# A change to a kernel

A Trainium2 kernel in raw Bass. Each change is traced through the code before it is run; then its result is given, and at the end why.

## The inputs

From the reference program:

~~~python
kernel_name = 'mk_flamingo_gated_d1_seqx_r4_6d3a7f'
~~~

The reference program's inputs, by name, type and shape:

~~~text
x: float32 [16, 128, 256]
ctx_1024: float32 [16, 128, 256]
g_xattn: float32 [1]
g_ffn: float32 [1]
L0_xattn_Wq: float32 [256, 256]
L0_xattn_Wk: float32 [256, 256]
L0_xattn_Wv: float32 [256, 256]
L0_xattn_Wo: float32 [256, 256]
L0_ffn_w1: float32 [1024, 256]
L0_ffn_conv_w: float32 [1024, 1, 3]
L0_ffn_conv_b: float32 [1024]
L0_ffn_w2: float32 [256, 1024]
~~~

## The kernel

This version passes the check below.

~~~python
from contextlib import ExitStack
import concourse.bass as bass
from concourse import mybir
F32 = mybir.dt.float32
F32R = mybir.dt.float32r
BF16 = mybir.dt.bfloat16
ALU = mybir.AluOpType
ACT = mybir.ActivationFunctionType
AX = mybir.AxisListType
P = 128
NB = 16
D = 256
KD = D // P
NH = 16
DH = D // NH
HID = 1024
NC_ = HID // P
NG = 4
GH = NH // NG
ROW = P // NG
VW = DH + 1
AVW = P
SB = 4
GT = SB * P
NGRP = NB // SB
F_LAG = SB + 2
F_STEP = NC_ // SB
EPS_LN = 1e-5
EPS_Q = 1e-5
QMAX = 127.0
WARM = 14
PIECES = 4
ROUND = 12582912.0
def wait(eng, sem, value):
    if isinstance(value, int) and value <= 0:
        return
    eng.wait_ge(sem, value)
def apart(eng, passed):
    eng.sem_inc(passed, 1)
def build(nc, x, ctxT, wqT, wkT, wvT, woT, w1T, w2T, cwb, gates, out):
    with ExitStack() as stack:
        def sb(name, shape, dt=F32):
            return stack.enter_context(nc.sbuf_tensor(name, shape, dt))
        def ps(name, cols):
            return stack.enter_context(nc.psum_tensor(name, [P, cols], F32))
        def sem(name):
            return stack.enter_context(nc.semaphore(name))
        ident = sb("ident", [P, P])
        ident16 = sb("ident16", [P, P], BF16)
        ones = sb("ones", [P, P])
        head_mask = sb("head_mask", [P, 2])
        shift_row = sb("shift_row", [P, 2])
        minus_half = sb("minus_half", [P, 1])
        minus_round = sb("minus_round", [P, 1])
        plus_round = sb("plus_round", [P, 1])
        wq = sb("wq", [P, KD * D])
        wk = sb("wk", [P, KD * D])
        wv = sb("wv", [P, KD * D])
        wo = sb("wo", [P, KD * D])
        w1f = sb("w1f", [P, KD * HID])
        w2f = sb("w2f", [P, NC_ * D])
        w1q = sb("w1q", [P, KD * HID], BF16)
        w2q = sb("w2q", [P, NC_ * D], BF16)
        conv = sb("conv", [P, 4 * NC_])
        gate_row = sb("gate_row", [1, 2])
        gate = sb("gate", [P, 2])
        abs_sum = sb("abs_sum", [P, 2])
        w_mean = sb("w_mean", [P, 2])
        w_scale = sb("w_scale", [P, 2])
        w_deq = sb("w_deq", [P, 2])
        xin = [sb(f"xin{i}", [P, D]) for i in range(2)]
        cin = [sb(f"cin{i}", [P, KD * P]) for i in range(2)]
        xres = sb("xres", [P, NB * D])
        stats1 = sb("stats1", [P, 6])
        mv1 = sb("mv1", [P, 2])
        var1 = sb("var1", [P, 1])
        rstd1 = sb("rstd1", [P, 1])
        xn = [sb(f"xn{i}", [P, D]) for i in range(2)]
        xnT = sb("xnT", [P, KD * P])
        QT = [sb(f"QT{i}", [P, KD * P]) for i in range(2)]
        KT = [sb(f"KT{i}", [P, KD * 2 * P]) for i in range(2)]
        Qs = sb("Qs", [P, KD * 2 * P])
        QTr = sb("QTr", [P, KD * P], F32R)
        KTr = sb("KTr", [P, KD * 2 * P], F32R)
        V = [sb(f"V{i}", [P, (NH - 1) * VW + AVW]) for i in range(2)]
        smax = sb("smax", [P, NH])
        negmax = sb("negmax", [P, KD * 2 * P])
        prob = [sb(f"prob{g}", [P, GH * P]) for g in range(NG)]
        rden = sb("rden", [P, NH])
        att = sb("att", [P, D])
        attT = sb("attT", [P, KD * P])
        stats2 = sb("stats2", [P, 6])
        mv2 = sb("mv2", [P, 2])
        var2 = sb("var2", [P, 1])
        rstd2 = sb("rstd2", [P, 1])
        xn2 = sb("xn2", [P, D])
        qa = sb("qa", [P, 4])
        xq = sb("xq", [P, D], BF16)
        deq_diag = sb("deq_diag", [P, P])
        xqT = sb("xqT", [P, KD * NB * P], BF16)
        deq = sb("deq", [P, NB * P])
        hid = [sb(f"hid{i}", [P, GT]) for i in range(2)]
        y = sb("y", [P, NGRP * NC_ * GT])
        z = [sb(f"z{i}", [P, HID]) for i in range(2)]
        zmax = [sb(f"zmax{i}", [P, 4]) for i in range(2)]
        zdeq = [sb(f"zdeq{i}", [P, 1]) for i in range(SB)]
        zq = [sb(f"zq{i}", [P, HID]) for i in range(2)]
        zqT = [sb(f"zqT{i}", [P, HID], BF16) for i in range(2)]
        ps_max2 = ps("ps_max2", 1024)
        ps_max = [ps_max2[:, 0:512], ps_max2[:, 512:1024]]
        ps_score = ps("ps_score", 1024)
        ps_proj = ps("ps_proj", 1024)
        ps_av = ps("ps_av", 512)
        ps_h = ps("ps_h", 512)
        ps_k, ps_v = ps_proj[:, 0:256], ps_proj[:, 256:512]
        ps_xT, ps_q = ps_proj[:, 512:768], ps_proj[:, 768:1024]
        ps_maxT = ps_score[:, 0:KD * 2 * P]
        shared = [ps_proj[:, 512:1024], ps_h[:, :]]
        ps_aT, ps_o = [b[:, 0:256] for b in shared], [b[:, 256:512] for b in shared]
        ps_xqT, ps_deq = [b[:, 0:128].bitcast(BF16) for b in shared], [b[:, 256:384] for b in shared]
        ps_setup = ps_proj[:, 0:4]
        ps_z, ps_zq = [ps_score, ps_max2], ps_proj
        ps_f = ps_av[:, 0:D]
        ident_zero, ident_done, ident16_done, const_done = (
            sem("ident_zero"), sem("ident_done"), sem("ident16_done"), sem("const_done"))
        shift_row_done, negmax_zero, v_ones = sem("shift_row_done"), sem("negmax_zero"), sem("v_ones")
        x_in = [sem(f"x_in{i}") for i in range(2)]
        c_in = [sem(f"c_in{i}") for i in range(2)]
        wk_in, wv_in, wq_in, wo_in = sem("wk_in"), sem("wv_in"), sem("wq_in"), sem("wo_in")
        small_in, gate_in, xres_in, w1_in, w2_in = (
            sem("small_in"), sem("gate_in"), sem("xres_in"), sem("w1_in"), sem("w2_in"))
        abs_done, sums_ready, gate_ready, gate_done = (
            sem("abs_done"), sem("sums_ready"), sem("gate_ready"), sem("gate_done"))
        mean_done, scale_done, deq_done, wq1_step, wq2_step = (
            sem("mean_done"), sem("scale_done"), sem("deq_done"), sem("wq1_step"), sem("wq2_step"))
        st1_done, mv1_done, var1_done, rstd1_done, xn_done = (
            sem("st1_done"), sem("mv1_done"), sem("var1_done"), sem("rstd1_done"), sem("xn_done"))
        xT_ready, xT_done, kv_ready, k_done, v_done, q_ready, q_done = (
            sem("xT_ready"), sem("xT_done"), sem("kv_ready"), sem("k_done"), sem("v_done"), sem("q_ready"), sem("q_done"))
        kr_done, qr_done, max_ready, max_done, neg_done, mT_ready, shift_done = (
            sem("kr_done"), sem("qr_done"), sem("max_ready"), sem("max_done"),
            sem("neg_done"), sem("mT_ready"), sem("shift_done"))
        score_ready, exp_done, av_ready, rden_done, att_done, aT_ready, aT_done, o_ready = (
            sem("score_ready"), sem("exp_done"), sem("av_ready"), sem("rden_done"), sem("att_done"),
            sem("aT_ready"), sem("aT_done"), sem("o_ready"))
        x1_done, st2_done, mv2_done, var2_done, rstd2_done, xn2_done, qa_step, round_done = (
            sem("x1_done"), sem("st2_done"), sem("mv2_done"), sem("var2_done"), sem("rstd2_done"),
            sem("xn2_done"), sem("qa_step"), sem("round_done"))
        diag_done, xq_ready, xq_done = sem("diag_done"), sem("xq_ready"), sem("xq_done")
        h_ready, raw_done, hid_done, tap1_done, tap0_done, conv_done, z_done = (
            sem("h_ready"), sem("raw_done"), sem("hid_done"), sem("tap1_done"), sem("tap0_done"), sem("conv_done"), sem("z_done"))
        zT_ready, zmax_step, zs_done, zdeq_done, zq_done, zqT_ready, zqT_done, f_ready, res_done = (
            sem("zT_ready"), sem("zmax_step"), sem("zs_done"), sem("zdeq_done"), sem("zq_done"),
            sem("zqT_ready"), sem("zqT_done"), sem("f_ready"), sem("res_done"))
        w1q_done, w2q_done, zqT_half = sem("w1q_done"), sem("w2q_done"), sem("zqT_half")
        gp_passed, dve_passed, act_passed = sem("gp_passed"), sem("dve_passed"), sem("act_passed")
        stored, const_ones, mask_done = sem("stored"), sem("const_ones"), sem("mask_done")
        block = stack.enter_context(nc.Block())
        def late_tiles(j, k):
            first = (None, (0, 1), (2, 4), (5, 7))[j]
            return () if first is None else range(first[k], (first + ((2, 5, 8)[j - 1],))[k + 1])
        def loads(b, p):
            return 8 * (b - p) + 16
        @block.sync
        def _(sp):
            def load_x(b, p):
                wait(sp, xn_done, b - 1)
                sp.dma_start(xin[p][:, :], x[bass.ds(b * P, P), :]).then_inc(x_in[p], 16)
            def load_c(b, p):
                wait(sp, kv_ready, b - 1)
                sp.dma_start(cin[p][:, :], ctxT[bass.ds(b * P, P), :]).then_inc(c_in[p], 16)
            tiled = "(k p) n -> p k n"
            def load_w(dst, src, k, done):
                sp.dma_start(dst[:, :].rearrange("p (k n) -> p k n", k=k), src.rearrange(tiled, p=P)).then_inc(done, 16)
            load_x(0, 0)
            load_c(0, 0)
            load_w(wk, wkT, KD, wk_in)
            load_w(wv, wvT, KD, wv_in)
            load_w(wq, wqT, KD, wq_in)
            load_x(1, 1)
            load_c(1, 1)
            sp.dma_start(gate_row[:, :], gates).then_inc(gate_in, 16)
            load_w(w1f, w1T, KD, w1_in)
            load_x(2, 0)
            load_w(w2f, w2T, NC_, w2_in)
            load_w(wo, woT, KD, wo_in)
            load_c(2, 0)
            load_x(3, 1)
            sp.dma_start(conv[:, :], cwb).then_inc(small_in, 16)
            sp.dma_start(xres[:, :].rearrange("p (b n) -> p b n", b=NB),
                         x.rearrange("(b p) n -> p b n", p=P)).then_inc(xres_in, 16)
            load_c(3, 1)
            with sp.Fori(4, NB - 1, 2) as i:
                for p in range(2):
                    load_x(i + p, p)
                    load_c(i + p, p)
            with sp.Fori(0, NB) as v:
                sp.wait_ge(res_done, v + 1)
                sp.dma_start(out[bass.ds(v * P, P), :], xres[:, bass.ds(v * D, D)]).then_inc(stored, 16)
            sp.wait_ge(stored, 16 * NB)
        @block.gpsimd
        def _(gp):
            gp.memset(ident[:, :], 0.0).then_inc(ident_zero, 1)
            gp.memset(minus_half[:, :], -0.5).then_inc(const_done, 1)
            gp.memset(minus_round[:, :], -ROUND).then_inc(const_done, 1)
            gp.memset(plus_round[:, :], ROUND).then_inc(const_done, 1)
            gp.wait_ge(ident_zero, 1)
            gp.affine_select(out=ident[:, :], in_=ident[:, :], compare_op=ALU.not_equal, fill=1.0, base=0,
                             pattern=[[-1, P]], channel_multiplier=1).then_inc(ident_done, 1)
            gp.wait_ge(const_done, 1)
            def inv_std(b, mv, var, rstd, mv_done, var_done, rstd_done):
                gp.wait_ge(mv_done, b + 1)
                apart(gp, gp_passed)
                gp.tensor_scalar(var[:, :], mv[:, 1:2], EPS_LN, None, ALU.add).then_inc(var_done, 1)
                gp.wait_ge(var_done, b + 1)
                gp.tensor_tensor(rstd[:, :], var[:, :], minus_half[:, :], ALU.pow).then_inc(rstd_done, 1)
            def inv_std1(b):
                inv_std(b, mv1, var1, rstd1, mv1_done, var1_done, rstd1_done)
            def inv_std2(b):
                inv_std(b, mv2, var2, rstd2, mv2_done, var2_done, rstd2_done)
            def dequantise(G, c):
                gp.wait_ge(raw_done, NC_ * G + c + 2)
                gp.wait_ge(conv_done, NC_ * G + c + 1)
                apart(gp, gp_passed)
                gp.tensor_tensor(hid[c % 2][:, :], y[:, bass.ds((G * NC_ + c) * GT, GT)], deq[:, bass.ds(G * GT, GT)],
                                 ALU.mult).then_inc(hid_done, 1)
            def step(b, ln=True, c=True, tiles=()):
                if ln:
                    inv_std1(b + 2)
                for tile in tiles[:F_STEP]:
                    dequantise(*tile)
                if c:
                    inv_std2(b - 1)
                for tile in tiles[F_STEP:]:
                    dequantise(*tile)
            inv_std1(0)
            inv_std1(1)
            step(0, c=False)
            for b in range(1, F_LAG):
                step(b)
            with gp.Fori(0, NGRP - 2) as G:
                for q in range(SB):
                    step(SB * G + F_LAG + q, tiles=[(G, F_STEP * q + i) for i in range(F_STEP)])
            for q in range(2):
                step(NB - 2 + q, ln=False, tiles=[(NGRP - 2, 2 * F_STEP * q + i) for i in range(2 * F_STEP)])
            inv_std2(NB - 1)
            for c in range(NC_):
                dequantise(NGRP - 1, c)
        @block.tensor
        def _(pe):
            def x_transpose(b, p):
                pe.wait_ge(xn_done, b + 1)
                wait(pe, q_done, b)
                wait(pe, x1_done, b - 2)
                wait(pe, xq_done, b - 3)
                for t in range(KD):
                    mm = pe.transpose(ps_xT[:, t * P:(t + 1) * P], xn[p][:, t * P:(t + 1) * P], ident[:, :])
                mm.then_inc(xT_ready, 1)
            def project_k(b, p):
                pe.wait_ge(c_in[p], loads(b, p))
                wait(pe, v_done, b)
                for t in range(KD):
                    for k in range(KD):
                        pe.matmul(ps_k[:, t * P:(t + 1) * P], wk[:, k * D + t * P:k * D + (t + 1) * P],
                                  cin[p][:, k * P:(k + 1) * P], start=(k == 0), stop=(k == KD - 1))
            def project_v(b, p):
                for k in range(KD):
                    mm = pe.matmul(ps_v, cin[p][:, k * P:(k + 1) * P], wv[:, k * D:(k + 1) * D],
                                   start=(k == 0), stop=(k == KD - 1))
                mm.then_inc(kv_ready, 1)
            def project_q(b):
                pe.wait_ge(xT_done, b + 1)
                for t in range(KD):
                    for k in range(KD):
                        mm = pe.matmul(ps_q[:, t * P:(t + 1) * P], wq[:, k * D + t * P:k * D + (t + 1) * P],
                                       xnT[:, k * P:(k + 1) * P], start=(k == 0), stop=(k == KD - 1))
                mm.then_inc(q_ready, 1)
            def row_scores(b, g):
                pe.wait_ge(kr_done, b + 1)
                pe.wait_ge(qr_done, b + 1)
                wait(pe, max_done, NG * b + g - 1)
                rows = slice(g * ROW, (g + 1) * ROW)
                for t in range(KD):
                    mm = pe.matmul(ps_max[g % 2][:, t * 2 * P:(t + 1) * 2 * P], QTr[rows, t * P:(t + 1) * P],
                                   KTr[rows, t * 2 * P:(t + 1) * 2 * P], start=True, stop=True)
                mm.then_inc(max_ready, 1)
            def max_transpose(b):
                pe.wait_ge(neg_done, b + 1)
                wait(pe, exp_done, NG * b - 1)
                for j in range(KD * 2):
                    mm = pe.transpose(ps_maxT[:, j * P:(j + 1) * P], negmax[:, j * P:(j + 1) * P], ident[:, :])
                mm.then_inc(mT_ready, 1)
            def scores(b, p, g):
                pe.wait_ge(k_done, b + 1)
                pe.wait_ge(shift_done, b + 1)
                wait(pe, exp_done, NG * b + g - 1)
                rows = slice(g * ROW, (g + 1) * ROW)
                for j in range(GH):
                    mm = pe.matmul(ps_score[:, (g % 2) * 512 + j * P:(g % 2) * 512 + (j + 1) * P],
                                   KT[p][rows, j * P:(j + 1) * P], Qs[rows, j * P:(j + 1) * P], start=True, stop=True)
                mm.then_inc(score_ready, 1)
            def weigh(b, p, g):
                pe.wait_ge(exp_done, NG * b + g + 1)
                if g == 0:
                    pe.wait_ge(v_done, b + 1)
                    wait(pe, att_done, b)
                for j in range(GH):
                    h = GH * g + j
                    mm = pe.matmul(ps_av[:, h * VW:h * VW + AVW], prob[g][:, j * P:(j + 1) * P],
                                   V[p][:, h * VW:h * VW + AVW], start=True, stop=True)
                mm.then_inc(av_ready, 1)
            def att_transpose(b, late=0):
                pe.wait_ge(att_done, b + 1)
                if late:
                    pe.wait_ge(raw_done, 1 + NC_ * (NGRP - 1))
                elif isinstance(b, int) and b + 3 > NB:
                    pe.wait_ge(xq_done, b - 1)
                else:
                    pe.wait_ge(q_done, b + 3)
                for t in range(KD):
                    mm = pe.transpose(ps_aT[late][:, t * P:(t + 1) * P], att[:, t * P:(t + 1) * P], ident[:, :])
                mm.then_inc(aT_ready, 1)
            def project_out(b, late=0):
                pe.wait_ge(aT_done, b + 1)
                for t in range(KD):
                    mm = pe.matmul(ps_o[late], attT[:, t * P:(t + 1) * P], wo[:, t * D:(t + 1) * D],
                                   start=(t == 0), stop=(t == KD - 1))
                mm.then_inc(o_ready, 1)
            def int_transpose(b, late=0):
                pe.wait_ge(diag_done, b + 1)
                pe.wait_ge(x1_done, min(b + 2, NB) if isinstance(b, int) else b + 2)
                if late:
                    wait(pe, xq_done, b)
                for k in range(KD):
                    pe.transpose(ps_xqT[late][:, k * P:(k + 1) * P], xq[:, k * P:(k + 1) * P], ident16[:, :])
                pe.matmul(ps_deq[late], ones[:, :], deq_diag[:, :], start=True, stop=True).then_inc(xq_ready, 1)
            def step(b, p, a=True, proj=True, c=True, d=True, extra=lambda k: None):
                n, np_ = b + 1, 1 - p
                if a and proj:
                    x_transpose(n, np_)
                    project_k(n, np_)
                    project_v(n, np_)
                max_transpose(b)
                extra(0)
                if a and proj:
                    project_q(n)
                scores(b, p, 0)
                if c:
                    att_transpose(b - 1)
                scores(b, p, 1)
                weigh(b, p, 0)
                if a:
                    row_scores(n, 0)
                if c:
                    project_out(b - 1)
                extra(1)
                scores(b, p, 2)
                weigh(b, p, 1)
                if a:
                    row_scores(n, 1)
                extra(2)
                scores(b, p, 3)
                if d:
                    int_transpose(b - 2)
                weigh(b, p, 2)
                if a:
                    row_scores(n, 2)
                extra(3)
                if a:
                    row_scores(n, 3)
                weigh(b, p, 3)
            def hidden(G, c):
                pe.wait_ge(raw_done, 1 + NC_ * G + c)
                pe.wait_ge(xq_done, SB * (G + 1))
                for k in range(KD):
                    mm = pe.matmul(ps_h[:, :], w1q[:, k * HID + c * P:k * HID + (c + 1) * P],
                                   xqT[:, bass.ds(k * NB * P + G * GT, GT)],
                                   start=(k == 0), stop=(k == KD - 1))
                mm.then_inc(h_ready, 1)
            def tiles(G, quarter, n=F_STEP):
                def place(k):
                    for i in range(n):
                        if i == k:
                            hidden(G, n * quarter + i)
                return place
            pe.wait_ge(ident_done, 1)
            for i in range(WARM):
                pe.matmul(ps_av[:, 0:P], ident[:, :], ident[:, :], start=True, stop=True)
            x_transpose(0, 0)
            pe.wait_ge(wk_in, 16)
            project_k(0, 0)
            pe.wait_ge(wv_in, 16)
            project_v(0, 0)
            pe.wait_ge(wq_in, 16)
            project_q(0)
            project_k(1, 1)
            x_transpose(1, 1)
            row_scores(0, 0)
            project_v(1, 1)
            row_scores(0, 1)
            project_q(1)
            row_scores(0, 2)
            row_scores(0, 3)
            pe.wait_ge(gate_in, 16)
            pe.wait_ge(const_ones, 1)
            pe.wait_ge(v_done, 2)
            pe.matmul(ps_setup[:, 0:2], ones[0:1, :], gate_row[:, :], start=True, stop=True)
            pe.wait_ge(abs_done, 1)
            pe.matmul(ps_setup[:, 2:4], ones[:, :], abs_sum[:, :], start=True, stop=True).then_inc(sums_ready, 1)
            pe.wait_ge(ident16_done, 1)
            pe.wait_ge(v_ones, 2)
            step(0, 0, proj=False, c=False, d=False)
            pe.wait_ge(wo_in, 16)
            pe.wait_ge(gate_done, 1)
            pe.wait_ge(mean_done, 1)
            step(1, 1, d=False)
            for b in range(2, F_LAG):
                step(b, b % 2)
            pe.wait_ge(w1q_done, PIECES)
            with pe.Fori(0, NGRP - 2) as G:
                for q in range(SB):
                    step(SB * G + F_LAG + q, q % 2, extra=tiles(G, q))
            for q in range(2):
                step(NB - 2 + q, q, a=(q == 0), extra=tiles(NGRP - 2, q, 2 * F_STEP))
            def z_transpose(G, j):
                pe.wait_ge(z_done, SB * G + j + 1)
                for c in range(NC_):
                    mm = pe.transpose(ps_z[j % 2][:, c * P:(c + 1) * P], z[j % 2][:, c * P:(c + 1) * P], ident[:, :])
                mm.then_inc(zT_ready, 1)
            def zq_transpose(G, j):
                pe.wait_ge(zq_done, SB * G + j + 1)
                for c in range(NC_):
                    mm = pe.transpose(ps_zq[:, c * P:(c + 1) * P], zq[j % 2][:, c * P:(c + 1) * P], ident[:, :])
                mm.then_inc(zqT_ready, 1)
            def project_down(v, j):
                wait(pe, res_done, v)
                pe.wait_ge(zqT_done, v + 1)
                pe.wait_ge(zqT_half, v + 1)
                for c in range(NC_):
                    mm = pe.matmul(ps_f, zqT[j % 2][:, c * P:(c + 1) * P], w2q[:, c * D:(c + 1) * D],
                                   start=(c == 0), stop=(c == NC_ - 1))
                mm.then_inc(f_ready, 1)
            def slots(G, first=False, last=False, extra=lambda j, k: None):
                for j in range(SB):
                    if j + 1 < SB:
                        z_transpose(G, j + 1)
                    elif not last:
                        z_transpose(G + 1, 0)
                    extra(j, 0)
                    if j > 0 or not first:
                        project_down(SB * G + j - 1, (j - 1) % 2)
                    extra(j, 1)
                    zq_transpose(G, j)
            def last_work(j, k):
                if (j, k) == (1, 0):
                    int_transpose(NB - 1, 1)
                for c in late_tiles(j, k):
                    hidden(NGRP - 1, c)
            att_transpose(NB - 1, 1)
            project_out(NB - 1, 1)
            pe.wait_ge(xq_done, NB - 2)
            pe.wait_ge(w2q_done, PIECES)
            z_transpose(0, 0)
            int_transpose(NB - 2, 1)
            slots(0, first=True, extra=last_work)
            with pe.Fori(1, NGRP - 1) as G:
                slots(G)
            slots(NGRP - 1, last=True)
            project_down(NB - 1, 1)
        @block.scalar
        def _(act):
            def x_copy(b):
                act.wait_ge(xT_ready, b + 1)
                act.activation(xnT[:, :], ps_xT, ACT.Copy).then_inc(xT_done, 1)
            def k_copy(b, p):
                act.wait_ge(kv_ready, b + 1)
                wait(act, score_ready, NG * (b - 1))
                for dst, bias, done in ((KT[p], shift_row, k_done), (KTr, None, kr_done)):
                    if dst is KTr:
                        wait(act, max_ready, NG * b)
                    for e in range(2):
                        ac = act.activation(dst[:, :].rearrange("p (t e k) -> p t e k", t=KD, e=2)[:, :, e, :],
                                            ps_k.rearrange("p (t k) -> p t k", t=KD),
                                            ACT.Identity if bias is not None else ACT.Copy,
                                            bias=bias[:, e:e + 1] if bias is not None else 0.0,
                                            scale=head_mask[:, e:e + 1])
                    ac.then_inc(done, 1)
            def v_copy(b, p):
                wait(act, av_ready, NG * (b - 1))
                act.activation(V[p][:, 0:NH * VW].rearrange("p (h w) -> p h w", w=VW)[:, :, 0:DH],
                               ps_v.rearrange("p (h w) -> p h w", w=DH), ACT.Copy).then_inc(v_done, 1)
            def q_copy(b, p):
                act.wait_ge(q_ready, b + 1)
                wait(act, shift_done, b - 1)
                act.activation(QTr[:, :], ps_q, ACT.Copy).then_inc(qr_done, 1)
                act.activation(QT[p][:, :], ps_q, ACT.Copy).then_inc(q_done, 1)
            def exponent(b, g):
                act.wait_ge(score_ready, NG * b + g + 1)
                wait(act, av_ready, NG * (b - 1) + g + 1)
                act.activation(prob[g][:, :], ps_score[:, (g % 2) * 512:(g % 2 + 1) * 512], ACT.Exp,
                               scale=DH ** -0.5).then_inc(exp_done, 1)
            def att_copy(b, late=0):
                act.wait_ge(aT_ready, b + 1)
                wait(act, o_ready, b)
                act.activation(attT[:, :], ps_aT[late], ACT.Copy).then_inc(aT_done, 1)
            def int_copy(b, late=0):
                act.wait_ge(xq_ready, b + 1)
                apart(act, act_passed)
                act.activation(xqT[:, :].rearrange("p (k n) -> p k n", n=NB * P)[:, :, bass.ds(b * P, P)],
                               ps_xqT[late].rearrange("p (k n) -> p k n", n=P), ACT.Copy)
                act.activation(deq[:, bass.ds(b * P, P)], ps_deq[late], ACT.Copy).then_inc(xq_done, 1)
            def step(b, p, a=True, proj=True, c=True, d=True, extra=lambda k: None):
                n, np_ = b + 1, 1 - p
                if a and proj:
                    x_copy(n)
                    k_copy(n, np_)
                    q_copy(n, np_)
                extra(0)
                exponent(b, 0)
                if a and proj:
                    v_copy(n, np_)
                if c:
                    att_copy(b - 1)
                exponent(b, 1)
                extra(1)
                exponent(b, 2)
                extra(2)
                exponent(b, 3)
                if d:
                    int_copy(b - 2)
                extra(3)
                extra(4)
            def raw_copy(G, c):
                act.wait_ge(h_ready, NC_ * G + c + 1)
                apart(act, act_passed)
                act.activation(y[:, bass.ds((G * NC_ + c) * GT, GT)], ps_h[:, :], ACT.Copy).then_inc(raw_done, 1)
            def middle_tap(G, c):
                act.wait_ge(hid_done, NC_ * G + c + 1)
                apart(act, act_passed)
                act.activation(y[:, bass.ds((G * NC_ + c) * GT, GT)], hid[c % 2][:, :], ACT.Identity,
                               bias=conv[:, 4 * c + 3:4 * c + 4],
                               scale=conv[:, 4 * c + 1:4 * c + 2]).then_inc(tap1_done, 1)
            def tiles(G, quarter, n=F_STEP):
                def place(k):
                    if 0 < k <= n and (n == F_STEP or quarter == 0 or k < n):
                        middle_tap(G, n * quarter + k - 1)
                    if k < n:
                        raw_copy(G, n * quarter + k)
                return place
            x_copy(0)
            act.wait_ge(mask_done, 1)
            act.wait_ge(v_ones, 2)
            act.wait_ge(shift_row_done, 1)
            k_copy(0, 0)
            v_copy(0, 0)
            q_copy(0, 0)
            act.wait_ge(w1_in, 16)
            act.activation(y[:, 0:KD * HID], w1f[:, :], ACT.Abs, accum_out=abs_sum[:, 0:1])
            x_copy(1)
            k_copy(1, 1)
            v_copy(1, 1)
            q_copy(1, 1)
            act.wait_ge(w2_in, 16)
            act.activation(y[:, KD * HID:2 * KD * HID], w2f[:, :], ACT.Abs,
                           accum_out=abs_sum[:, 1:2]).then_inc(abs_done, 1)
            act.wait_ge(sums_ready, 1)
            act.activation(gate[:, :], ps_setup[:, 0:2], ACT.Tanh).then_inc(gate_done, 1)
            step(0, 0, proj=False, c=False, d=False)
            step(1, 1, d=False)
            for b in range(2, F_LAG):
                step(b, b % 2)
            act.wait_ge(small_in, 16)
            with act.Fori(0, NGRP - 2) as G:
                for q in range(SB):
                    step(SB * G + F_LAG + q, q % 2, extra=tiles(G, q))
            for q in range(2):
                step(NB - 2 + q, q, a=(q == 0), extra=tiles(NGRP - 2, q, 2 * F_STEP))
            def silu(G, j):
                act.wait_ge(conv_done, NC_ * (G + 1) + 2)
                apart(act, act_passed)
                act.activation(z[j % 2][:, :].rearrange("p (c n) -> p c n", n=P),
                               y[:, bass.ds(G * NC_ * GT, NC_ * GT)].rearrange("p (c s n) -> p s c n", c=NC_, n=P)[:, j],
                               ACT.Silu).then_inc(z_done, 1)
            def quantise(G, j):
                act.wait_ge(zs_done, SB * G + j + 1)
                act.activation(zq[j % 2][:, :], ps_z[j % 2][:, :], ACT.Identity, bias=plus_round[:, :],
                               scale=zmax[j % 2][:, 2:3]).then_inc(zq_done, 1)
            def quantised_copy(G, j):
                act.wait_ge(zqT_ready, SB * G + j + 1)
                act.activation(zqT[j % 2][:, 0:HID // 2], ps_zq[:, 0:HID // 2], ACT.Identity,
                               bias=minus_round[:, :]).then_inc(zqT_done, 1)
            def slots(G, last=False, extra=lambda j, k: None):
                for j in range(SB):
                    extra(j, 0)
                    quantise(G, j)
                    extra(j, 1)
                    if j + 2 < SB:
                        silu(G, j + 2)
                    elif not last:
                        silu(G + 1, j + 2 - SB)
                    quantised_copy(G, j)
            def last_work(j, k):
                if (j, k) == (1, 0):
                    int_copy(NB - 1, 1)
                for c in late_tiles(j, k):
                    raw_copy(NGRP - 1, c)
                    if c > 0:
                        middle_tap(NGRP - 1, c - 1)
                if (j, k) == (SB - 1, 1):
                    middle_tap(NGRP - 1, NC_ - 1)
            att_copy(NB - 1, 1)
            silu(0, 0)
            middle_tap(NGRP - 2, NC_ - 1)
            silu(0, 1)
            int_copy(NB - 2, 1)
            act.wait_ge(const_done, 3)
            slots(0, extra=last_work)
            with act.Fori(1, NGRP - 1) as G:
                slots(G)
            slots(NGRP - 1, last=True)
        @block.vector
        def _(dve):
            def at(b):
                return xres[:, bass.ds(b * D, D)]
            def norm_stats1(b, p):
                dve.wait_ge(x_in[p], loads(b, p))
                dve.bn_stats(stats1[:, :], xin[p][:, :]).then_inc(st1_done, 1)
                dve.wait_ge(st1_done, b + 1)
                apart(dve, dve_passed)
                dve.bn_aggr(mv1[:, :], stats1[:, :]).then_inc(mv1_done, 1)
            def norm1(b, p):
                dve.wait_ge(rstd1_done, b + 1)
                wait(dve, xT_ready, b - 1)
                dve.tensor_scalar(xn[p][:, :], xin[p][:, :], mv1[:, 0:1], rstd1[:, :],
                                  ALU.subtract, ALU.mult).then_inc(xn_done, 1)
            def row_max(b, g):
                dve.wait_ge(max_ready, NG * b + g + 1)
                dve.tensor_reduce(smax[:, g * GH:(g + 1) * GH],
                                  ps_max[g % 2].rearrange("p (j k) -> p j k", j=GH),
                                  AX.X, ALU.max).then_inc(max_done, 1)
            def negate_max(b):
                cols = negmax[:, :].rearrange("p (t e g f d) -> p t e g f d", t=KD, e=2, g=NG, f=2)
                sm = smax[:, :].rearrange("p (g t e) -> p t e g", g=NG, t=KD)
                dve.wait_ge(max_done, NG * (b + 1))
                wait(dve, mT_ready, b)
                for e in range(2):
                    ins = dve.tensor_scalar(cols[:, :, e, :, 1 - e, 0], sm[:, :, e, :], -1.0, None, ALU.mult)
                ins.then_inc(neg_done, 1)
            def shift_q(b, p):
                dve.wait_ge(mT_ready, b + 1)
                dve.wait_ge(q_done, b + 1)
                for e in range(2):
                    qs, mT = (a.rearrange("p (t e q) -> p t e q", t=KD, e=2)[:, :, e, :] for a in (Qs[:, :], ps_maxT))
                    ins = dve.scalar_tensor_tensor(qs, QT[p][:, :].rearrange("p (t q) -> p t q", t=KD),
                                                   head_mask[:, e:e + 1], mT, ALU.mult, ALU.add)
                ins.then_inc(shift_done, 1)
            def normalise(b):
                av = ps_av[:, 0:NH * VW].rearrange("p (h w) -> p h w", w=VW)
                dve.wait_ge(av_ready, NG * (b + 1))
                dve.reciprocal(rden[:, :].unsqueeze(2), av[:, :, DH:VW]).then_inc(rden_done, 1)
                dve.wait_ge(rden_done, b + 1)
                wait(dve, aT_ready, b)
                dve.tensor_tensor(att[:, :].rearrange("p (h w) -> p h w", w=DH), av[:, :, 0:DH],
                                  rden[:, :].unsqueeze(2).broadcast_to([P, NH, DH]), ALU.mult).then_inc(att_done, 1)
            def residual1(b, late=0):
                dve.wait_ge(o_ready, b + 1)
                dve.scalar_tensor_tensor(at(b), ps_o[late], gate[:, 0:1], at(b), ALU.mult, ALU.add).then_inc(x1_done, 1)
                dve.wait_ge(x1_done, b + 1)
                apart(dve, dve_passed)
                dve.bn_stats(stats2[:, :], at(b)).then_inc(st2_done, 1)
                dve.wait_ge(st2_done, b + 1)
                apart(dve, dve_passed)
                dve.bn_aggr(mv2[:, :], stats2[:, :]).then_inc(mv2_done, 1)
            def quantise1(b):
                dve.wait_ge(rstd2_done, b + 1)
                dve.tensor_scalar(xn2[:, :], at(b), mv2[:, 0:1], rstd2[:, :],
                                  ALU.subtract, ALU.mult).then_inc(xn2_done, 1)
                dve.wait_ge(xn2_done, b + 1)
                dve.tensor_reduce(qa[:, 0:1], xn2[:, :], AX.X, ALU.max,
                                  apply_absolute_value=True).then_inc(qa_step, 1)
                dve.wait_ge(qa_step, 3 * b + 1)
                dve.tensor_scalar(qa[:, 1:2], qa[:, 0:1], EPS_Q, 1.0 / QMAX, ALU.max, ALU.mult).then_inc(qa_step, 1)
                dve.wait_ge(qa_step, 3 * b + 2)
                dve.tensor_scalar(qa[:, 3:4], qa[:, 1:2], w_mean[:, 0:1], None, ALU.mult)
                dve.reciprocal(qa[:, 2:3], qa[:, 1:2]).then_inc(qa_step, 1)
                dve.wait_ge(qa_step, 3 * b + 3)
                dve.tensor_scalar(xn2[:, :], xn2[:, :], qa[:, 2:3], ROUND, ALU.mult, ALU.add).then_inc(round_done, 1)
                wait(dve, xq_ready, b)
                dve.tensor_scalar(deq_diag[:, :], ident[:, :], qa[:, 3:4], None, ALU.mult)
                dve.wait_ge(round_done, b + 1)
                dve.tensor_scalar(xq[:, :], xn2[:, :], ROUND, None, ALU.subtract).then_inc(diag_done, 1)
            def step(b, p, a=True, ln=True, c=True, d=True, extra=lambda k: None):
                n = b + 1
                if ln:
                    norm_stats1(b + 2, p)
                shift_q(b, p)
                if d:
                    quantise1(b - 2)
                if ln:
                    norm1(b + 2, p)
                extra(0)
                if a:
                    row_max(n, 0)
                if c:
                    residual1(b - 1)
                extra(1)
                if a:
                    row_max(n, 1)
                extra(2)
                extra(3)
                if a:
                    row_max(n, 2)
                    row_max(n, 3)
                    negate_max(n)
                normalise(b)
                extra(4)
            def outer_taps(G, cs):
                h3 = [hid[c % 2][:, :].rearrange("p (s n) -> p s n", n=P) for c in cs]
                y3 = [y[:, bass.ds((G * NC_ + c) * GT, GT)].rearrange("p (s n) -> p s n", n=P) for c in cs]
                for h, o, c in zip(h3, y3, cs):
                    dve.wait_ge(tap1_done, NC_ * G + c + 1)
                    dve.scalar_tensor_tensor(o[:, :, 1:P], h[:, :, 0:P - 1], conv[:, 4 * c:4 * c + 1], o[:, :, 1:P],
                                             ALU.mult, ALU.add).then_inc(tap0_done, 1)
                for h, o, c in zip(h3, y3, cs):
                    dve.wait_ge(tap0_done, NC_ * G + c + 1)
                    dve.scalar_tensor_tensor(o[:, :, 0:P - 1], h[:, :, 1:P], conv[:, 4 * c + 2:4 * c + 3],
                                             o[:, :, 0:P - 1], ALU.mult, ALU.add).then_inc(conv_done, 1)
            def tiles(G, quarter, n=F_STEP):
                first, half = n * quarter, n // 2
                taps = {k: [] for k in range(SB + 1)}
                for i in range(half):
                    taps[i + 2].append(first + i)
                    if quarter > 0:
                        taps[i].append(first - half + i)
                if n == F_STEP and quarter == SB - 1:
                    taps[3].append(first + 1)
                def place(k):
                    if taps[k]:
                        outer_taps(G, taps[k])
                return place
            def ternary(k, wf, wt, i, step_done, done):
                if k == PIECES:
                    return
                n = KD * HID // PIECES
                wf, wt = wf[:, k * n:(k + 1) * n], wt[:, k * n:(k + 1) * n]
                dve.wait_ge(scale_done, 1)
                dve.tensor_scalar(wf, wf, w_scale[:, i:i + 1], 1.0, ALU.mult, ALU.min).then_inc(step_done, 1)
                dve.wait_ge(step_done, 2 * k + 1)
                dve.tensor_scalar(wf, wf, -1.0, ROUND, ALU.max, ALU.add).then_inc(step_done, 1)
                dve.wait_ge(step_done, 2 * k + 2)
                dve.tensor_scalar(wt, wf, ROUND, None, ALU.subtract).then_inc(done, 1)
            norm_stats1(0, 0)
            norm1(0, 0)
            norm_stats1(1, 1)
            norm1(1, 1)
            dve.memset(ones[:, :], 1.0).then_inc(const_ones, 1)
            dve.memset(negmax[:, :], 0.0).then_inc(negmax_zero, 1)
            for i in range(2):
                dve.memset(V[i][:, NH * VW:], 0.0)
                dve.memset(V[i][:, 0:NH * VW].rearrange("p (h w) -> p h w", w=VW)[:, :, DH:VW], 1.0).then_inc(v_ones, 1)
            for i in range(2):
                dve.memset(hid[i][:, 0:1], 0.0).then_inc(conv_done, 1)
            dve.memset(hid[0][:, 1:2], 0.0).then_inc(raw_done, 1)
            dve.wait_ge(ident_done, 1)
            dve.tensor_copy(ident16[:, :], ident[:, :]).then_inc(ident16_done, 1)
            dve.tensor_reduce(head_mask[:, :], ident[:, :].rearrange("p (g e d) -> p e g d", e=2, d=DH),
                              AX.XY, ALU.add).then_inc(mask_done, 1)
            for e in range(2):
                ins = dve.tensor_reduce(shift_row[:, e:e + 1],
                                        ident[:, :].rearrange("p (g f d) -> p g f d", g=NG, f=2)[:, :, 1 - e, 0],
                                        AX.X, ALU.add)
            ins.then_inc(shift_row_done, 1)
            for g in range(NG):
                row_max(0, g)
            dve.wait_ge(negmax_zero, 1)
            negate_max(0)
            step(0, 0, c=False, d=False)
            dve.wait_ge(sums_ready, 1)
            dve.tensor_scalar(w_mean[:, :], ps_setup[:, 2:4], 1.0 / (HID * D), EPS_Q,
                              ALU.mult, ALU.max).then_inc(mean_done, 1)
            dve.wait_ge(mean_done, 1)
            dve.wait_ge(gate_done, 1)
            dve.reciprocal(w_scale[:, :], w_mean[:, :]).then_inc(scale_done, 1)
            dve.tensor_scalar(w_deq[:, 0:1], w_mean[:, 1:2], gate[:, 1:2], None, ALU.mult).then_inc(deq_done, 1)
            dve.wait_ge(xres_in, 16)
            step(1, 1, d=False)
            step(2, 0, extra=lambda k: ternary(k, w1f, w1q, 0, wq1_step, w1q_done))
            step(3, 1, extra=lambda k: ternary(k, w2f, w2q, 1, wq2_step, w2q_done))
            step(4, 0)
            step(5, 1)
            dve.wait_ge(small_in, 16)
            with dve.Fori(0, NGRP - 2) as G:
                for q in range(SB):
                    step(SB * G + F_LAG + q, q % 2, extra=tiles(G, q))
            for q in range(2):
                step(NB - 2 + q, q, a=(q == 0), ln=False, extra=tiles(NGRP - 2, q, 2 * F_STEP))
            def token_scale(G, j):
                v = SB * G + j
                m = zmax[j % 2]
                dve.wait_ge(zT_ready, v + 1)
                dve.tensor_reduce(m[:, 0:1], ps_z[j % 2][:, :], AX.X, ALU.max,
                                  apply_absolute_value=True).then_inc(zmax_step, 1)
                dve.wait_ge(zmax_step, 2 * v + 1)
                dve.tensor_scalar(m[:, 1:2], m[:, 0:1], EPS_Q, 1.0 / QMAX, ALU.max, ALU.mult).then_inc(zmax_step, 1)
                dve.wait_ge(zmax_step, 2 * v + 2)
                dve.reciprocal(m[:, 2:3], m[:, 1:2]).then_inc(zs_done, 1)
                dve.tensor_scalar(zdeq[j][:, :], m[:, 1:2], w_deq[:, 0:1], None, ALU.mult).then_inc(zdeq_done, 1)
            def residual2(v, j):
                dve.wait_ge(f_ready, v + 1)
                dve.wait_ge(zdeq_done, v + 1)
                dve.scalar_tensor_tensor(at(v), ps_f, zdeq[j][:, :], at(v),
                                         ALU.mult, ALU.add).then_inc(res_done, 1)
            def quantised_copy(G, j):
                dve.wait_ge(zqT_ready, SB * G + j + 1)
                dve.tensor_scalar(zqT[j % 2][:, HID // 2:HID], ps_zq[:, HID // 2:HID], ROUND, None,
                                  ALU.subtract).then_inc(zqT_half, 1)
            def slots(G, first=False, last=False, extra=lambda j, k: None):
                for j in range(SB):
                    if j + 1 < SB:
                        token_scale(G, j + 1)
                    elif not last:
                        token_scale(G + 1, 0)
                    extra(j, 0)
                    if j > 0 or not first:
                        residual2(SB * G + j - 1, (j - 1) % SB)
                    extra(j, 1)
                    quantised_copy(G, j)
            def last_work(j, k):
                if (j, k) == (0, 0):
                    outer_taps(NGRP - 2, [NC_ - 1])
                for c in late_tiles(j, k):
                    if c > 0:
                        outer_taps(NGRP - 1, [c - 1])
                if (j, k) == (SB - 1, 1):
                    outer_taps(NGRP - 1, [NC_ - 1])
            quantise1(NB - 2)
            outer_taps(NGRP - 2, [NC_ - 2])
            residual1(NB - 1, 1)
            dve.wait_ge(deq_done, 1)
            token_scale(0, 0)
            quantise1(NB - 1)
            slots(0, first=True, extra=last_work)
            with dve.Fori(1, NGRP - 1) as G:
                slots(G)
            slots(NGRP - 1, last=True)
            residual2(NB - 1, SB - 1)
def kernel(x, ctx_1024, g_xattn, g_ffn, L0_xattn_Wq, L0_xattn_Wk, L0_xattn_Wv, L0_xattn_Wo,
           L0_ffn_w1, L0_ffn_conv_w, L0_ffn_conv_b, L0_ffn_w2):
    import numpy as np
    import concourse.bacc as bacc
    from concourse.bass_utils import run_bass_kernel_spmd
    ctx = np.asarray(ctx_1024).reshape(NB, P, KD, P).transpose(0, 3, 2, 1)
    taps = np.asarray(L0_ffn_conv_w).reshape(NC_, P, 3).transpose(1, 0, 2)
    bias = np.asarray(L0_ffn_conv_b).reshape(NC_, P, 1).transpose(1, 0, 2)
    def heads(w):
        return np.asarray(w).reshape(KD, NG, 2, DH, D).transpose(1, 0, 2, 3, 4).reshape(D, D)
    arrays = {
        "x": np.asarray(x).reshape(NB * P, D),
        "ctxT": ctx.reshape(NB * P, KD * P),
        "wqT": np.asarray(L0_xattn_Wq).T,
        "wkT": np.asarray(L0_xattn_Wk).T,
        "wvT": heads(L0_xattn_Wv).T,
        "woT": heads(np.asarray(L0_xattn_Wo).T),
        "w1T": np.asarray(L0_ffn_w1).T,
        "w2T": np.asarray(L0_ffn_w2).T,
        "cwb": np.concatenate([taps, bias], axis=2).reshape(P, 4 * NC_),
        "gates": np.concatenate([np.asarray(g_xattn), np.asarray(g_ffn)]).reshape(1, 2),
    }
    arrays = {k: np.ascontiguousarray(v) for k, v in arrays.items()}
    nc = bacc.Bacc("TRN2", target_bir_lowering=False, num_devices=1)
    aps = [nc.dram_tensor(k, v.shape, F32, kind="ExternalInput").ap() for k, v in arrays.items()]
    out = nc.dram_tensor("out", (NB * P, D), F32, kind="ExternalOutput").ap()
    build(nc, *aps, out)
    r = run_bass_kernel_spmd(nc, [arrays], core_ids=[0])
    return r.results[0]["out"].reshape(NB, P, D)
~~~

## The check

Each version is built for the chip and then run in the instruction-level simulator with its race detector on. The run must end, and the outputs must be finite and agree with the reference within bounds. A version can fail by a data race, a semaphore race, a deadlock, NaN or inf, wrong values, a read of memory that it has not written, or a refusal by the build. The simulator fills memory that was never written with NaN and refuses most reads of bytes that still belong to an earlier tile.

## Change 1, to the kernel above

~~~diff
--- before.py
+++ after.py
@@ -118,7 +118,7 @@
         shared = [ps_proj[:, 512:1024], ps_h[:, :]]
         ps_aT, ps_o = [b[:, 0:256] for b in shared], [b[:, 256:512] for b in shared]
         ps_xqT, ps_deq = [b[:, 0:128].bitcast(BF16) for b in shared], [b[:, 256:384] for b in shared]
-        ps_setup = ps_proj[:, 0:4]
+        ps_setup = ps_h[:, 0:4]
         ps_z, ps_zq = [ps_score, ps_max2], ps_proj
         ps_f = ps_av[:, 0:D]
         ident_zero, ident_done, ident16_done, const_done = (
@@ -340,7 +340,8 @@
                     x_transpose(n, np_)
                     project_k(n, np_)
                     project_v(n, np_)
-                max_transpose(b)
+                if not a or proj:
+                    max_transpose(b)
                 extra(0)
                 if a and proj:
                     project_q(n)
@@ -393,30 +394,30 @@
             project_v(0, 0)
             pe.wait_ge(wq_in, 16)
             project_q(0)
+            row_scores(0, 0)
+            row_scores(0, 1)
+            x_transpose(1, 1)
+            row_scores(0, 2)
             project_k(1, 1)
-            x_transpose(1, 1)
-            row_scores(0, 0)
+            row_scores(0, 3)
             project_v(1, 1)
-            row_scores(0, 1)
+            max_transpose(0)
             project_q(1)
-            row_scores(0, 2)
-            row_scores(0, 3)
+            pe.wait_ge(ident16_done, 1)
+            pe.wait_ge(v_ones, 2)
+            step(0, 0, proj=False, c=False, d=False)
             pe.wait_ge(gate_in, 16)
             pe.wait_ge(const_ones, 1)
-            pe.wait_ge(v_done, 2)
             pe.matmul(ps_setup[:, 0:2], ones[0:1, :], gate_row[:, :], start=True, stop=True)
             pe.wait_ge(abs_done, 1)
             pe.matmul(ps_setup[:, 2:4], ones[:, :], abs_sum[:, :], start=True, stop=True).then_inc(sums_ready, 1)
-            pe.wait_ge(ident16_done, 1)
-            pe.wait_ge(v_ones, 2)
-            step(0, 0, proj=False, c=False, d=False)
             pe.wait_ge(wo_in, 16)
-            pe.wait_ge(gate_done, 1)
-            pe.wait_ge(mean_done, 1)
             step(1, 1, d=False)
             for b in range(2, F_LAG):
                 step(b, b % 2)
             pe.wait_ge(w1q_done, PIECES)
+            pe.wait_ge(gate_done, 1)
+            pe.wait_ge(mean_done, 1)
             with pe.Fori(0, NGRP - 2) as G:
                 for q in range(SB):
                     step(SB * G + F_LAG + q, q % 2, extra=tiles(G, q))
@@ -449,10 +450,10 @@
                     extra(j, 0)
                     if j > 0 or not first:
                         project_down(SB * G + j - 1, (j - 1) % 2)
+                    zq_transpose(G, j)
                     extra(j, 1)
-                    zq_transpose(G, j)
             def last_work(j, k):
-                if (j, k) == (1, 0):
+                if (j, k) == (0, 1):
                     int_transpose(NB - 1, 1)
                 for c in late_tiles(j, k):
                     hidden(NGRP - 1, c)
@@ -472,10 +473,10 @@
             def x_copy(b):
                 act.wait_ge(xT_ready, b + 1)
                 act.activation(xnT[:, :], ps_xT, ACT.Copy).then_inc(xT_done, 1)
-            def k_copy(b, p):
+            def k_copy(b, p, rounded=True):
                 act.wait_ge(kv_ready, b + 1)
                 wait(act, score_ready, NG * (b - 1))
-                for dst, bias, done in ((KT[p], shift_row, k_done), (KTr, None, kr_done)):
+                for dst, bias, done in ((KT[p], shift_row, k_done), (KTr, None, kr_done))[:2 if rounded else 1]:
                     if dst is KTr:
                         wait(act, max_ready, NG * b)
                     for e in range(2):
@@ -551,21 +552,24 @@
             act.wait_ge(mask_done, 1)
             act.wait_ge(v_ones, 2)
             act.wait_ge(shift_row_done, 1)
-            k_copy(0, 0)
+            k_copy(0, 0, rounded=False)
+            q_copy(0, 0)
             v_copy(0, 0)
-            q_copy(0, 0)
-            act.wait_ge(w1_in, 16)
-            act.activation(y[:, 0:KD * HID], w1f[:, :], ACT.Abs, accum_out=abs_sum[:, 0:1])
             x_copy(1)
             k_copy(1, 1)
             v_copy(1, 1)
             q_copy(1, 1)
-            act.wait_ge(w2_in, 16)
-            act.activation(y[:, KD * HID:2 * KD * HID], w2f[:, :], ACT.Abs,
-                           accum_out=abs_sum[:, 1:2]).then_inc(abs_done, 1)
+            def weight_sums(k):
+                if k == 1:
+                    act.wait_ge(w1_in, 16)
+                    act.activation(y[:, 0:KD * HID], w1f[:, :], ACT.Abs, accum_out=abs_sum[:, 0:1])
+                if k == 2:
+                    act.wait_ge(w2_in, 16)
+                    act.activation(y[:, KD * HID:2 * KD * HID], w2f[:, :], ACT.Abs,
+                                   accum_out=abs_sum[:, 1:2]).then_inc(abs_done, 1)
+            step(0, 0, proj=False, c=False, d=False, extra=weight_sums)
             act.wait_ge(sums_ready, 1)
             act.activation(gate[:, :], ps_setup[:, 0:2], ACT.Tanh).then_inc(gate_done, 1)
-            step(0, 0, proj=False, c=False, d=False)
             step(1, 1, d=False)
             for b in range(2, F_LAG):
                 step(b, b % 2)
@@ -591,16 +595,16 @@
                                bias=minus_round[:, :]).then_inc(zqT_done, 1)
             def slots(G, last=False, extra=lambda j, k: None):
                 for j in range(SB):
+                    quantise(G, j)
                     extra(j, 0)
-                    quantise(G, j)
-                    extra(j, 1)
                     if j + 2 < SB:
                         silu(G, j + 2)
                     elif not last:
                         silu(G + 1, j + 2 - SB)
                     quantised_copy(G, j)
+                    extra(j, 1)
             def last_work(j, k):
-                if (j, k) == (1, 0):
+                if (j, k) == (0, 1):
                     int_copy(NB - 1, 1)
                 for c in late_tiles(j, k):
                     raw_copy(NGRP - 1, c)
@@ -770,6 +774,12 @@
                                         ident[:, :].rearrange("p (g f d) -> p g f d", g=NG, f=2)[:, :, 1 - e, 0],
                                         AX.X, ALU.add)
             ins.then_inc(shift_row_done, 1)
+            dve.wait_ge(kv_ready, 1)
+            dve.wait_ge(mask_done, 1)
+            for e in range(2):
+                ins = dve.tensor_scalar(KTr[:, :].rearrange("p (t e k) -> p t e k", t=KD, e=2)[:, :, e, :],
+                                        ps_k.rearrange("p (t k) -> p t k", t=KD), head_mask[:, e:e + 1], None, ALU.mult)
+            ins.then_inc(kr_done, 1)
             for g in range(NG):
                 row_max(0, g)
             dve.wait_ge(negmax_zero, 1)
@@ -823,8 +833,8 @@
                     extra(j, 0)
                     if j > 0 or not first:
                         residual2(SB * G + j - 1, (j - 1) % SB)
+                    quantised_copy(G, j)
                     extra(j, 1)
-                    quantised_copy(G, j)
             def last_work(j, k):
                 if (j, k) == (0, 0):
                     outer_taps(NGRP - 2, [NC_ - 1])
~~~

### Trace

1. Hunks in order.
   - `ps_setup` moves from `ps_proj[:, 0:4]` to `ps_h[:, 0:4]`.
   - The PE `step` skips `max_transpose` when `a and not proj`.
   - The PE prologue is reordered: `max_transpose(0)` is explicit, the setup matmuls follow `step(0)`, `wait_ge(v_done, 2)` goes, and the gate/mean waits move before the main loop.
   - PE `slots` puts `zq_transpose` before `extra(j, 1)`, and `int_transpose(15)` moves to (0,1).
   - `k_copy` gains `rounded`. The ACT prologue runs `q_copy(0)` before `v_copy(0)`, and the weight sums move into `step(0)`.
   - ACT `slots` runs `quantise` first and `extra(j, 1)` last, with `int_copy(15)` at (0,1).
   - DVE writes block 0 of `KTr` from `ps_k` and increments `kr_done`.
   - DVE `slots` runs `quantised_copy` before `extra(j, 1)`.

2. `ps_setup` in `ps_h`: who else uses that bank early? Warm-up writes `ps_av`, and the late `shared[1]` uses come after the loops. The first `hidden` comes after `pe.wait_ge(gate_done, 1)` and `pe.wait_ge(mean_done, 1)`, so both readers finish before it is overwritten. Dropping `v_done >= 2` loses nothing, since it guarded `ps_proj`. The second `start=True` clears bits but not data, as the Trainium skill's PSUM page says, so columns 0:2 survive.

3. PE prologue, does it advance? After `project_q(0)`, `row_scores(0, 0)` needs `kr_done` 1 (DVE) and `qr_done` 1 (ACT `q_copy(0)`).
   - DVE needs only `kv_ready` 1 and `mask_done`.
   - ACT runs `k_copy`, then `q_copy` on `q_ready` 1, already issued by PE.
   - `row_scores(0, 1)` has no max wait.
   - `x_transpose(1, 1)` needs `xn_done` 2 and `q_done` 1.
   - `row_scores(0, 2)` needs `max_done` 1, which DVE reaches.
   - `project_k(1, 1)` needs `v_done` 1.
   - `row_scores(0, 3)` needs `max_done` 2.
   - `max_transpose(0)` needs `neg_done` 1, after four row maxima.
   - `project_q(1)` needs `xT_done` 2 from `x_copy(1)`.

   No cycle appears.

4. Can `project_k(1, 1)` overwrite `ps_k` while DVE still reads it? `v_done` no longer covers that reader. PE has already passed `kr_done >= 1` in `row_scores(0, 0)`, and that increment is on the second DVE instruction of an in-order engine. ACT's `KT[0]` reads precede `v_copy(0)`. Overwrite excluded.

5. `kr_done` now has two producers. ACT's increment for block 1 sits behind `wait(act, max_ready, NG * b)`, that is 4. PE reaches 4 only after passing `kr_done >= 1`. So only DVE can meet the value 1, and DVE's `KTr` write precedes ACT's. `QTr` for block 1 is written after the same wait, so block 0's readers are finished.

6. The new DVE operands: `ps_k` is the one PSUM tensor input, fp32; `head_mask` is a `[P, 1]` pointer scalar; the output is SBUF `F32R`. Both `e` halves cover all of `KTr`, with the same values as the ACT copy. `head_mask` is covered by `mask_done`. All legal.

7. Does that DVE read share a bank with ACT? `ps_k` and `ps_v` form bank 0 of `ps_proj`. ACT `k_copy(0, 0, rounded=False)` and the DVE instructions both start from `kv_ready` 1, and nothing orders them. The Trainium skill's PSUM page says that even read against read by ScalarE and VectorE in one bank and quadrant raises a collision on the chip. Neither access writes PSUM, though, so values cannot depend on order in a simulator that does not model the collision. The printed lines do not show whether the detector counts two reads. This stays open.

8. A second such pair: `ACT.Tanh` reads `ps_setup[:, 0:2]` and DVE's `w_mean` reads `ps_setup[:, 2:4]`, both after `sums_ready`. Before, ACT ran Tanh ahead of its `step(0)`, and DVE's `normalise(0)` depended on those exponents, so they were ordered. Now ACT's `step(0)` precedes Tanh and nothing orders the two. Again both only read, on disjoint columns.

9. `step(0)` without early sums: ACT runs exponent 0, exponent 1, the `w1f` sum, exponent 2, the `w2f` sum, exponent 3. PE's `scores(0, 0, 3)` needs `exp_done` 2 and `weigh(3)` needs 4. PE waits on `abs_done` only after `step(0)`, and ACT's sums need only the loads. Sync's earlier waits, `xn_done` 1 for `load_x(2, 0)` among them, are met. `ternary` writes `w1f` after `scale_done`, which descends from `abs_done`. `residual1(0)` reads `gate` after DVE's `gate_done` wait. No stall or unordered write.

10. `max_transpose` condition: `step(0)` has `a` true and `proj` false, so it skips; the explicit call supplies `mT_ready` 1. `step(15)` has `a` false, so it runs. Each block gets exactly one.

11. Tail, slot 0: PE does `zq_transpose(0, 0)` and then `int_transpose(15, 1)`, needing `diag_done` 16, `x1_done` 16 and `xq_done` 15. DVE ran `quantise1(15)` before slots, and ACT ran `int_copy(14)`. ACT copies 15 after `quantised_copy(0, 0)`, whose source PE has issued. `hidden(3, 0)` in slot 1 needs `xq_done` 16 and finds it.

12. Tail, slots 1 to 3. ACT (1,1): raw 1, tap 0; DVE (1,1): outer 0. ACT (2,0): raw 2, tap 1, raw 3, tap 2. Tap 2 needs `hid` 2, which needs outer 0: issued earlier on DVE. Tap 3 at (2,1) needs outer 1 from DVE (2,0). At (3,0), taps 4 and 5 need outers 2 and 3; at (3,1), taps 6 and 7 need outers 4 and 5 from DVE (3,0). None waits on later work. `hidden` c waits on raw c-1, earlier in ACT's queue.

13. Tail buffer reuse. `silu(j+2)` still follows `quantise(j)`, and its `z_done` gates `z_transpose(j+2)` onto the same `ps_z`. `project_down(j-1)` waits on both `zqT` halves before `zq_transpose(j)` overwrites `ps_zq`. `zq` and `zqT` reuse stays behind `zqT_ready`. The order between these calls is unchanged; only extras moved.

14. Weighing: deadlock, count errors and overwrites closed. The riskiest access is DVE's block-0 read of `ps_k`; its overwrite is closed by `pe.wait_ge(kr_done, b + 1)` before `project_k(1, 1)`. The unordered same-bank reads of steps 7 and 8 are the only way left to fail, as B, if the detector counts two reads as a bank conflict. The forecast is a pass, with sizeable doubt on that point.

Verdict before the run: it passes the check (chance of passing: 59 in 100).

### Result

The version failed with a data race.

~~~text
PsumBankConflict: PSUM bank conflict (core 0): Activation READ(ps_proj) and the earlier DVE READ(ps_proj) both use PSUM bank 4, partitions 0-31, and nothing orders them: the earlier instruction is DVE instruction #20 and engine Activation is only synchronized with DVE instructions through #19.
Prior Instruction I-3258 : DVE TensorScalarPtr wait:S[mask_done]>=1 out=[dt.float32r@KTr_set:[[512, 128], [256, 2], [1, 128]]] in=[dt.float32@ps_proj_set:[[1024, 128], [1, 256]], dt.float32@head_mask_set:[[2, 128], [1, 1]]] op0=AluOpType.mult reverse0=False op1=AluOpType.bypass reverse1=False apply_transpose=False is_tensor_scalar_addr=False is_scalar_tensor_tensor=False is_tensor_tensor_scan=False negate_second_output=False 
Current Instruction I-2359 : ACT Activation wait:S[kv_ready]>=1 out=[dt.float32@KT0_set:[[512, 128], [256, 2], [1, 128]]] in=[dt.float32@ps_proj_set:[[1024, 128], [1, 256]], dt.float32@shift_row_set:[[2, 128], [1, 1]], dt.float32@head_mask_set:[[2, 128], [1, 1]], 0] func=ActivationFunctionType.Identity 
~~~

## Trying a fix

Step 7 found this: the DVE `KTr` read and ACT's `KT0` read both follow `kv_ready` in bank 4 unordered. ACT must wait for `kr_done` before `k_copy(0, 0, rounded=False)`. Step 8's pair in `ps_h` is the same slip; moving DVE's `gate_done` wait before `w_mean` orders it.

~~~diff
--- before.py
+++ after.py
@@ -553,4 +553,5 @@
             act.wait_ge(v_ones, 2)
             act.wait_ge(shift_row_done, 1)
+            act.wait_ge(kr_done, 1)
             k_copy(0, 0, rounded=False)
             q_copy(0, 0)
@@ -787,8 +788,8 @@
             step(0, 0, c=False, d=False)
             dve.wait_ge(sums_ready, 1)
+            dve.wait_ge(gate_done, 1)
             dve.tensor_scalar(w_mean[:, :], ps_setup[:, 2:4], 1.0 / (HID * D), EPS_Q,
                               ALU.mult, ALU.max).then_inc(mean_done, 1)
             dve.wait_ge(mean_done, 1)
-            dve.wait_ge(gate_done, 1)
             dve.reciprocal(w_scale[:, :], w_mean[:, :]).then_inc(scale_done, 1)
             dve.tensor_scalar(w_deq[:, 0:1], w_mean[:, 1:2], gate[:, 1:2], None, ALU.mult).then_inc(deq_done, 1)
~~~

`kr_done` sits on DVE's second `KTr` instruction, so both reads precede ACT's reads of `ps_k` and `ps_v`; DVE needs nothing from ACT to reach it. ACT's own `kr_done` increment comes after this wait, so the count is safe. Tanh needs only `sums_ready`, so DVE's earlier `gate_done` wait closes no cycle. The remaining risk is a fault in the reordered tail that the early stop hid. Chance of passing: 87 in 100.

The patched version passed the check.

The run confirms that the two orders together clear the check; neither was run alone, and the patched version was not run on a chip. It cures the fault, giving up the overlap of DVE's block-0 `KTr` writes with ACT's `KT[0]` copy. "ACT must wait" is too strong: DVE waiting for `v_done` 1, after ACT's reads of `ps_k` and `ps_v`, would order them too, though that was not run.

## Why change 1 failed

The deciding rule is on the Trainium skill's PSUM page: two engines may not access one bank and quadrant together, reads against reads included. Before the change ACT alone read `ps_k`, making both `KT` and `KTr` from it. On a chip, overlapping reads raise `PSUM_COLLISION`, status 1004, and mostly return wrong data; whether these would overlap in time was not run.

The trace in hindsight. Step 7 found the exact pair and the rule, then left it open: "The printed lines do not show whether the detector counts two reads." The check fails a version for a data race, and the skill page includes reads against reads. With both readers released by `kv_ready` 1, that supported a forecast of failure before the run. Step 14 then ranked this open fault below a pass.

Step 8 named a second pair of the same kind. Disjoint columns do not separate accesses to one bank. The patched version puts DVE's `w_mean` read after Tanh through `gate_done`. Whether the checker would have reported that pair was not run.

The counts in steps 3, 5, 9, 11 and 12 hold on recount.

To carry over. When a change gives a PSUM bank and quadrant a second engine that reads or writes it, or removes the order between two engines already there, look for an order between the two accesses themselves, by one wait or through a chain of waits. A shared producer semaphore, disjoint columns or the absence of a write does not make them safe.
